# Attention layer stack with layer norm, rotary projection and expert feed-forward

A Trainium2 kernel in raw Bass, and a series of changes to it. Each change is traced through the code, then its result is given.

The kernel keeps 4096 tokens of activations `X` on chip and takes them through `project`, `attend` and `feed_forward`, each a block in which the engines run their own instruction streams. `project` and `feed_forward` walk eight chunks of 512 tokens in pairs through `chunk_pairs`, normalising on the vector engine, transposing and multiplying on the tensor engine, and alternating buffers by `p`. `project` splits queries and keys into three BF16 parts that the sync engine stores to `qk_parts`; `attend` walks four batches and four head quads by step lists from `quad_steps`, with PSUM slots counted by `a_ready` and `a_free`. `feed_forward` routes each token by its largest logits and adds weighted outputs of eight experts to `X`. Counting semaphores order the engines against each other, and initial increments stand for buffers that are free at the start.

## The inputs

The reference program's inputs, by name, type and shape:

~~~text
L0_attn_a_x: float32 [4, 1024, 128]
L0_attn_a_w_qkv: float32 [128, 384]
L0_attn_a_w_proj: float32 [128, 128]
L0_attn_b_wq: float32 [128, 128]
L0_attn_b_bq: float32 [128]
L0_attn_b_wk: float32 [128, 128]
L0_attn_b_bk: float32 [128]
L0_attn_b_wv: float32 [128, 128]
L0_attn_b_bv: float32 [128]
L0_attn_b_wo: float32 [128, 128]
L0_attn_b_bo: float32 [128]
L0_attn_b_rot_cos: float32 [512, 4]
L0_attn_b_rot_sin: float32 [512, 4]
L0_ffn_router_w: float32 [8, 128]
L0_ffn_w1_all: float32 [8, 128, 128]
L0_ffn_w2_all: float32 [8, 128, 128]
~~~

## The kernel

This version passes the check below. Parts that the changes do not touch are left out, as marked.

~~~python
from contextlib import ExitStack
import numpy as np
import concourse.bass as bass
from concourse import mybir
F32 = mybir.dt.float32
BF16 = mybir.dt.bfloat16
U32 = mybir.dt.uint32
ALU = mybir.AluOpType
ACT = mybir.ActivationFunctionType
AX = mybir.AxisListType
P = 128
BATCH, T, C = 4, 1024, 128
HEADS = 16
D = C // HEADS
TOKENS = BATCH * T
TILES = TOKENS // P
CHUNK = 512
CT = CHUNK // P
CHUNKS = TOKENS // CHUNK
EXPERTS = 8
EPS = 1e-5
SCALE = float(np.float32(D) ** np.float32(-0.5))
PARTS = 3
MROW = 96
KROWS = MROW + PARTS
QUAD = 4
QUADS = HEADS // QUAD
KB = T // P
HT = T // HEADS
VW = D + 1
NEG = -1.0e30
SCORE_SLOTS = 4
WEIGHT_GROUPS = 2
MAX_SLOTS = 2
def flat(n):
    return slice(n * C, (n + 1) * C)
def apart(engine, passed):
    engine.sem_inc(passed, 1)
def layer_norm_stats(nc, sb, sem, X, mv, rstd):
    stats = sb("stats", [P, TILES, 6], F32)
    std = sb("std", [P, TILES], F32)
    stats_done = sem("stats_done")
    aggr_done = sem("aggr_done")
    var_ready = sem("var_ready")
    std_ready = sem("std_ready")
    rstd_ready = sem("rstd_ready")
    def vector_part(dve):
        with dve.Fori(0, TILES // 4) as i:
            for u in range(4):
                dve.bn_stats(stats[:, bass.ds(i * 4 + u, 1), :],
                             X[:, bass.ds(i * (4 * C) + u * C, C)]).then_inc(stats_done, 1)
        dve.wait_ge(stats_done, TILES)
        for t in range(TILES):
            dve.bn_aggr(mv[:, t, :], stats[:, t, :]).then_inc(aggr_done, 1)
        dve.wait_ge(aggr_done, TILES)
        dve.tensor_scalar(std[:, :], mv[:, :, 1], EPS, None, ALU.add).then_inc(var_ready, 1)
        dve.wait_ge(std_ready, 1)
        dve.reciprocal(rstd[:, :], std[:, :]).then_inc(rstd_ready, 1)
        dve.wait_ge(rstd_ready, 1)
    def scalar_part(act):
        act.wait_ge(var_ready, 1)
        act.activation(std[:, :], std[:, :], ACT.Sqrt).then_inc(std_ready, 1)
    return vector_part, scalar_part
def chunk_pairs(engine, steps):
    with engine.Fori(0, CHUNKS // 2 - 1) as i:
        for p in range(2):
            steps(i, p, False)
    for p in range(2):
        steps(CHUNKS // 2 - 1, p, p == 1)
def project(nc, outer, name, X, W, V, qk_parts, ident):
    rope = "q_turned" in W
    sides = ["q", "q_turned", "k", "k_turned"] if rope else ["q", "k"]
    NJ = len(sides)
    FULL_FROM = 0 if rope else 2
    STORES = 16 * 2 * PARTS
    with ExitStack() as ctx:
        def sb(n, shape, dt):
            return ctx.enter_context(nc.sbuf_tensor(f"{name}_{n}", shape, dt))
        def psum(n, shape, dt=F32):
            return ctx.enter_context(nc.psum_tensor(f"{name}_{n}", shape, dt))
        def sem(n):
            return outer.enter_context(nc.semaphore(f"{name}_{n}"))
        mv = sb("mv", [P, TILES, 2], F32)
        rstd = sb("rstd", [P, TILES], F32)
        xn = sb("xn", [P, 2, CHUNK], F32)
        xT = sb("xT", [P, 2, CHUNK], F32)
        full = sb("full", [P, 2, 2, CHUNK], F32)
        turned = sb("turned", [P, 2, 2, CHUNK], F32)
        rest = sb("rest", [P, 2, 2, CHUNK], F32)
        parts = sb("parts", [P, 2, 2, PARTS * CHUNK], BF16)
        psT = psum("psT", [P, CHUNK])
        psJ = psum("psJ", [P, NJ, CHUNK])
        psV = psum("psV", [P, 2, CHUNK])
        stats_vector, stats_scalar = layer_norm_stats(nc, sb, sem, X, mv, rstd)
        normed = sem("normed")
        transposed = sem("transposed")
        xT_ready = sem("xT_ready")
        projected = sem("projected")
        taken = sem("taken")
        v_ready = sem("v_ready")
# ... lines 101 to 104 left out
        part2 = sem("part2")
        part3 = sem("part3")
        stored = [sem(f"stored{p}") for p in range(2)]
        block = ctx.enter_context(nc.Block())
        @block.sync
        def _(sp):
            def steps(i, p, last):
                sp.wait_ge(part3, i * 4 + (2 * p + 2 + 4))
                for s in range(2):
                    for r in range(PARTS):
                        src = parts[:, p, s, r * CHUNK:(r + 1) * CHUNK]
                        if rope:
                            dst = qk_parts[s][r][:, bass.ds(i * (2 * CHUNK) + p * CHUNK, CHUNK)]
                        else:
                            dst = qk_parts[s][r].rearrange("h p t -> p h t")[
                                :, bass.ds(i * (2 * CHUNK // HT) + p * (CHUNK // HT), CHUNK // HT), :]
                            src = src.rearrange("p (h t) -> p h t", t=HT)
                        sp.dma_start(dst, src).then_inc(stored[p], 16)
            chunk_pairs(sp, steps)
            for p in range(2):
                sp.wait_ge(stored[p], STORES * (CHUNKS // 2))
        @block.gpsimd
        def _(pool):
            pool.sem_inc(part3, 4)
            def steps(i, p, last):
                for s in range(2):
                    pool.wait_ge(rest1, i * 4 + (2 * p + s + 1))
                    pool.wait_ge(part2, i * 4 + (2 * p + s + 1))
                    pool.tensor_tensor(parts[:, p, s, 2 * CHUNK:3 * CHUNK], rest[:, p, s, :],
                                       parts[:, p, s, CHUNK:2 * CHUNK], ALU.subtract).then_inc(part3, 1)
            chunk_pairs(pool, steps)
        @block.scalar
        def _(act):
            if rope:
                act.sem_inc(v_stored, 2)
            stats_scalar(act)
            def copy_xT(i, p):
                act.wait_ge(transposed, i * 2 + (p + 1 + 2))
                act.wait_ge(v_ready, i * 2 + (p + 1))
                act.copy(xT[:, p, :], psT[:, :]).then_inc(xT_ready, 1)
            copy_xT(0, 0)
            def steps(i, p, last):
                if not last:
                    copy_xT(i if p == 0 else i + 1, 1 - p)
                act.wait_ge(stored[p], i * STORES)
                for s in range(2):
                    act.wait_ge(full_ready, i * 4 + (2 * p + s + 1 + FULL_FROM))
                    act.copy(parts[:, p, s, 0:CHUNK], full[:, p, s, :]).then_inc(part1, 1)
                for s in range(2):
                    act.wait_ge(rest1, i * 4 + (2 * p + s + 1))
                    act.copy(parts[:, p, s, CHUNK:2 * CHUNK], rest[:, p, s, :]).then_inc(part2, 1)
                if rope:
                    act.wait_ge(v_ready, i * 2 + (p + 1 + 2))
                    act.copy(V[:, bass.ds(i * 128 + p * 64, 64), 0:D],
                             psV[:, p, :].rearrange("p (a d) -> p a d", d=D)).then_inc(v_stored, 1)
            chunk_pairs(act, steps)
# ... lines 161 to 176 left out
            def steps(i, p, last):
                if not last:
                    norm(i if p == 0 else i + 1, 1 - p)
                for s in range(2):
                    dve.wait_ge(part3, i * 4 + (2 * p + s + 1))
                    if rope:
                        half = slice(p * CHUNK, (p + 1) * CHUNK)
                        for w, (to, table) in enumerate(((full, W["cos"]), (turned, W["sin"]))):
                            dve.wait_ge(projected, i * (2 * NJ) + (NJ * p + 2 * s + w + 1))
                            dve.tensor_tensor(to[:, p, s, :], psJ[:, 2 * s + w, :], table[:, half],
                                              ALU.mult).then_inc(taken, 1)
                        dve.wait_ge(taken, i * (2 * NJ) + (NJ * p + 2 * s + 2 + NJ))
                        dve.tensor_tensor(full[:, p, s, :], full[:, p, s, :], turned[:, p, s, :],
                                          ALU.add).then_inc(full_ready, 1)
                    else:
                        dve.wait_ge(projected, i * (2 * NJ) + (NJ * p + s + 1))
                        if s == 0:
                            dve.tensor_scalar(full[:, p, s, :], psJ[:, s, :], W["gain"], W["gain_bq"],
                                              ALU.mult, ALU.add).then_inc(full_ready, 1)
                        else:
                            dve.tensor_scalar(full[:, p, s, :], psJ[:, s, :], W["bk"], None,
                                              ALU.add).then_inc(full_ready, 1)
                for s in range(2):
                    dve.wait_ge(part1, i * 4 + (2 * p + s + 1))
                    dve.tensor_tensor(rest[:, p, s, :], full[:, p, s, :], parts[:, p, s, 0:CHUNK],
                                      ALU.subtract).then_inc(rest1, 1)
                if not rope:
                    dve.wait_ge(v_ready, i * 2 + (p + 1 + 2))
                    dve.tensor_tensor(V[:, bass.ds(i * 128 + p * 64, 64), 0:D],
                                      psV[:, p, :].rearrange("p (a d) -> p a d", d=D),
                                      W["bv"].rearrange("p (a d) -> p a d", d=D), ALU.add).then_inc(v_stored, 1)
            chunk_pairs(dve, steps)
        @block.tensor
        def _(pe):
            pe.sem_inc(transposed, 2)
            pe.sem_inc(v_ready, 2)
            def transpose(i, p, copied):
                pe.wait_ge(normed, i * 8 + (4 * p + 4))
                if copied:
                    pe.wait_ge(xT_ready, i * 2 + p)
                for u in range(CT):
                    last = pe.transpose(psT[:, flat(u)], xn[:, p, flat(u)], ident)
                last.then_inc(transposed, 1)
            transpose(0, 0, False)
            def steps(i, p, last):
                pe.wait_ge(xT_ready, i * 2 + (p + 1))
                if not last:
                    transpose(i if p == 0 else i + 1, 1 - p, True)
                for w, side in enumerate(sides):
                    if rope:
                        pe.wait_ge(taken, i * (2 * NJ) + (NJ * p + w + 1))
                    else:
                        pe.wait_ge(full_ready, i * 4 + (2 * p + w + 1))
                    pe.matmul(psJ[:, w, :], W[side], xT[:, p, :], start=True, stop=True).then_inc(projected, 1)
                pe.wait_ge(v_stored, i * 2 + (p + 1))
                if rope:
                    for u in range(CT):
                        mm = pe.matmul(psV[:, p, flat(u)], xT[:, p, flat(u)], W["v"], start=True, stop=True)
                else:
                    wv = W["v"].rearrange("c (kb g d) -> c g kb d", g=2, d=D)
                    for h in range(CHUNK // HT):
                        for g in range(2):
                            mm = pe.matmul(psV[g * HT:(g + 1) * HT, p, h * HT:(h + 1) * HT],
                                           xT[:, p, h * HT:(h + 1) * HT], wv[:, g], start=True, stop=True)
                mm.then_inc(v_ready, 1)
            chunk_pairs(pe, steps)
def feed_forward(nc, outer, name, X, W, ident, out_dma):
    with ExitStack() as ctx:
        def sb(n, shape, dt):
            return ctx.enter_context(nc.sbuf_tensor(f"{name}_{n}", shape, dt))
        def psum(n, shape, dt=F32):
            return ctx.enter_context(nc.psum_tensor(f"{name}_{n}", shape, dt))
        def sem(n):
            return outer.enter_context(nc.semaphore(f"{name}_{n}"))
        HS, YS = 3, 2
# ... lines 252 to 265 left out
        chosen = sb("chosen", [P, 2, CT, EXPERTS], F32)
        weight = sb("weight", [P, 2, CT * EXPERTS], F32)
        psT = psum("psT", [P, CHUNK])
        psR = psum("psR", [P, CHUNK])
        psH = psum("psH", [P, HS, CHUNK])
        psY = psum("psY", [P, YS, CHUNK])
        stats_vector, stats_scalar = layer_norm_stats(nc, sb, sem, X, mv, rstd)
        normed = sem("normed")
        transposed = sem("transposed")
        xT_ready = sem("xT_ready")
        routed = sem("routed")
        gate_step = sem("gate_step")
        GATE_STEPS = 21
        gap_ready = sem("gap_ready")
        egap_ready = sem("egap_ready")
        h_ready = sem("h_ready")
        relued = sem("relued")
        hidden_ready = sem("hidden_ready")
        y_ready = sem("y_ready")
        added = sem("added")
        out_stored = sem("out_stored")
        passed = sem("passed")
        block = ctx.enter_context(nc.Block())
        if out_dma is not None:
            @block.sync
            def _(sp):
                def steps(i, p, last):
                    sp.wait_ge(added, i * (2 * EXPERTS * CT) + ((p + 1) * EXPERTS * CT + CT * YS))
                    out_dma(sp, i, p, out_stored)
                chunk_pairs(sp, steps)
                sp.wait_ge(out_stored, 32 * CHUNKS)
        @block.scalar
        def _(act):
            act.sem_inc(relued, HS)
            act.sem_inc(hidden_ready, 2)
            stats_scalar(act)
            def copy_xT(i, p):
                act.wait_ge(transposed, i * 2 + (p + 1 + 2))
                act.wait_ge(y_ready, i * (2 * EXPERTS) + EXPERTS * p)
                act.copy(xT[:, p, :], psT[:, :]).then_inc(xT_ready, 1)
            copy_xT(0, 0)
            def steps(i, p, last):
                act.wait_ge(gap_ready, i * 2 + (p + 1))
                act.activation(egap[:, :], gap[:, :], ACT.Exp).then_inc(egap_ready, 1)
                for e in range(EXPERTS):
                    n = EXPERTS * p + e
                    act.wait_ge(h_ready, i * (2 * EXPERTS) + (n + 1))
                    act.wait_ge(hidden_ready, i * (2 * EXPERTS) + (n + 1))
                    act.activation(relu[:, e % 2, :], psH[:, e % HS, :], ACT.Relu).then_inc(relued, 1)
                    act.wait_ge(relued, i * (2 * EXPERTS) + (n + 1 + HS))
                    act.wait_ge(y_ready, i * (2 * EXPERTS) + (n - 1 + EXPERTS))
                    act.activation(hidden[:, e % 2, :], relu[:, e % 2, :], ACT.Square).then_inc(hidden_ready, 1)
                    if e == 5 and not last:
                        copy_xT(i if p == 0 else i + 1, 1 - p)
            chunk_pairs(act, steps)
        @block.vector
        def _(dve):
            dve.sem_inc(added, CT * YS)
            stats_vector(dve)
            def norm(i, p):
                dve.wait_ge(transposed, i * 2 + (p + 1))
                for u in range(CT):
                    t = i * 8 + (4 * p + u)
                    dve.tensor_scalar(xn[:, p, flat(u)], X[:, bass.ds(i * (8 * C) + (4 * p + u) * C, C)],
                                      mv[:, bass.ds(t, 1), 0], rstd[:, bass.ds(t, 1)],
                                      ALU.subtract, ALU.mult).then_inc(normed, 1)
            norm(0, 0)
            def steps(i, p, last):
                base = i * (2 * GATE_STEPS) + GATE_STEPS * p
                at_step = 0
                def wide(x):
                    return x.unsqueeze(2).broadcast_to([P, CT, EXPERTS])
                dve.wait_ge(routed, i * 2 + (p + 1))
                dve.tensor_copy(logits[:, :, :], psR[:, 0:CT * EXPERTS].rearrange("p (u e) -> p u e", e=EXPERTS)
                                ).then_inc(gate_step, 1)
                dve.wait_ge(gate_step, base + 1)
                apart(dve, passed)
                for u in range(CT):
                    dve.max(top[:, u, :], logits[:, u, :]).then_inc(gate_step, 1)
                dve.wait_ge(gate_step, base + 5)
                dve.tensor_tensor(gap[:, :], top[:, :, 1], top[:, :, 0], ALU.subtract).then_inc(gap_ready, 1)
                for u in range(CT):
                    dve.max_index(top_at[:, u, :], top[:, u, :], logits[:, u, :]).then_inc(gate_step, 1)
# ... lines 349 to 366 left out
                                  chosen[:, 0, :, :], chosen[:, 1, :, :], ALU.add).then_inc(gate_step, 4)
                if not last:
                    norm(i if p == 0 else i + 1, 1 - p)
                dve.wait_ge(gate_step, base + GATE_STEPS)
                for e in range(EXPERTS):
                    n = EXPERTS * p + e
                    dve.wait_ge(y_ready, i * (2 * EXPERTS) + (n + 1 + EXPERTS))
                    for u in range(CT):
                        if e > 0 and u == 0:
                            dve.wait_ge(added, i * (2 * EXPERTS * CT) + (n * CT + CT * YS))
                        x = X[:, bass.ds(i * (8 * C) + (4 * p + u) * C, C)]
                        w = weight[:, p, u * EXPERTS + e:u * EXPERTS + e + 1]
                        dve.scalar_tensor_tensor(x, psY[:, e % YS, flat(u)], w, x, ALU.mult, ALU.add
                                                 ).then_inc(added, 1)
            chunk_pairs(dve, steps)
        @block.tensor
        def _(pe):
            pe.sem_inc(transposed, 2)
            pe.sem_inc(y_ready, EXPERTS)
            def transpose(i, p, copied):
                pe.wait_ge(normed, i * 8 + (4 * p + 4))
                if copied:
                    pe.wait_ge(xT_ready, i * 2 + p)
                for u in range(CT):
                    last = pe.transpose(psT[:, flat(u)], xn[:, p, flat(u)], ident)
                last.then_inc(transposed, 1)
            transpose(0, 0, False)
            def steps(i, p, last):
                def outputs(e):
                    n = EXPERTS * p + e
                    pe.wait_ge(hidden_ready, i * (2 * EXPERTS) + (n + 1 + 2))
                    pe.wait_ge(added, i * (2 * EXPERTS * CT) + (n * CT + CT))
                    for u in range(CT):
                        mm = pe.matmul(psY[:, e % YS, flat(u)], hidden[:, e % 2, flat(u)], W["w2"][:, e, :],
                                       start=True, stop=True)
                    mm.then_inc(y_ready, 1)
                pe.wait_ge(xT_ready, i * 2 + (p + 1))
                for u in range(CT):
                    mm = pe.matmul(psR[:, u * EXPERTS:(u + 1) * EXPERTS], xT[:, p, flat(u)], W["router"],
                                   start=True, stop=True)
                mm.then_inc(routed, 1)
                for e in range(EXPERTS):
                    n = EXPERTS * p + e
                    pe.wait_ge(relued, i * (2 * EXPERTS) + (n + (2 if e < HS else 1)))
                    pe.matmul(psH[:, e % HS, :], W["w1"][:, e, :], xT[:, p, :], start=True, stop=True
                              ).then_inc(h_ready, 1)
                    if e >= 1:
                        outputs(e - 1)
                    if e == 3 and not last:
                        transpose(i if p == 0 else i + 1, 1 - p, True)
                outputs(EXPERTS - 1)
            chunk_pairs(pe, steps)
def quad_steps(causal, has_previous, has_next):
    groups = [(h, kb) for h in range(2) for kb in range(4 * (h + 1) if causal else KB)]
    maxima = max_units(causal) if has_next else []
    units = QUAD * len(groups)
    first_half = QUAD * sum(h == 0 for h, _ in groups)
    steps, emitted, all_at = [], 0, None
    for g, (h, kb) in enumerate(groups):
        for j in range(QUAD):
            s = QUAD * g + j
            steps.append(("scores", h, kb, j))
            want = min(len(maxima), -(-len(maxima) * (s + 1) * 100 // (units * 84)))
            while emitted < want:
                steps.append(("max", maxima[emitted]))
                emitted += 1
            if has_next and all_at is None and emitted == len(maxima):
                all_at = s
            if all_at is not None and s == all_at + 4:
                steps.append(("turn_max",))
            if has_previous and s == 5:
                steps.append(("turn_out", 1, 1))
            if s == first_half + 9:
                steps.append(("turn_out", 0, 0))
        if g >= 1:
            steps.append(("weigh",) + groups[g - 1])
    steps.append(("weigh",) + groups[-1])
    return steps
# ... lines 445 to 453 left out
def attend(nc, outer, name, causal, X, V, qk_parts, w_out, bias_out, ident, ident_bf, mask, x_dram, max_dram):
    with ExitStack() as ctx:
        def sb(n, shape, dt):
            return ctx.enter_context(nc.sbuf_tensor(f"{name}_{n}", shape, dt))
        def psum(n, shape, dt=F32):
            return ctx.enter_context(nc.psum_tensor(f"{name}_{n}", shape, dt))
        def sem(n):
            return outer.enter_context(nc.semaphore(f"{name}_{n}"))
        Q = [sb(f"Q{s}", [P, QUAD * T], BF16) for s in range(QUADS)]
        K = [sb(f"K{s}", [P, QUAD * T], BF16) for s in range(QUADS)]
# ... lines 464 to 477 left out
        NLOAD = 2 * PARTS * PARTS
# ... lines 479 to 491 left out
        rows_stored = sem("rows_stored")
        rows_loaded = sem("rows_loaded")
        inverted = sem("inverted")
        x_stored = sem("x_stored")
        x_loaded = sem("x_loaded")
        x_biased = sem("x_biased")
        passed = sem("passed")
        first_units = max_units(causal)
        plans = [quad_steps(causal, q > 0, True) for q in range(QUADS)]
        last_plan = quad_steps(causal, True, False)
        U = sum(s[0] == "scores" for s in plans[0])
        G = U // QUAD
        G_HALF = 4 if causal else KB
        DIAG = QUAD * KB
        USES = ("max", "turn_max", "turn_out")
        def uses(steps):
            return sum(s[0] in USES for s in steps)
        A_FIRST = len(first_units) + 1
        A_START = [sum(uses(x) for x in plans[:q]) for q in range(QUADS + 1)]
        A_BATCH = A_START[QUADS] + 1 + 4
        assert A_BATCH % MAX_SLOTS == 0 and U % (QUAD * WEIGHT_GROUPS) == 0 and U % SCORE_SLOTS == 0
        def span(buf, rows, j, start, n):
            return buf[0:rows, j * T + start:j * T + start + n]
        def batches(engine, steps):
            with engine.Fori(0, BATCH - 1) as b:
                steps(b, False)
            steps(BATCH - 1, True)
        def a_at(b, q, within=0):
            return b * A_BATCH + (A_FIRST + A_START[q] + within)
        def slot(q, within):
            return (A_FIRST + A_START[q] + within) % MAX_SLOTS
        def plan(q, last):
            return last_plan if last and q == QUADS - 1 else plans[q]
        def following(b, q, by=1):
            return (b if q + by < QUADS else b + 1), (q + by) % QUADS
        block = ctx.enter_context(nc.Block())
        @block.sync
        def _(sp):
            if x_dram is not None:
                sp.dma_start(x_dram.rearrange("(t p) c -> p t c", p=P),
                             X[:, :].rearrange("p (t c) -> p t c", c=C)).then_inc(x_stored, 16)
                sp.wait_ge(x_stored, 16)
                for b in range(BATCH):
                    for g in range(2):
# ... lines 536 to 538 left out
            def load(b, q):
                for s, buf in enumerate((Q[q], K[q])):
                    for i in range(PARTS):
                        for j in range(PARTS):
# ... lines 543 to 550 left out
                            dst = buf[row:row + D, :].rearrange("p (j t) -> p j t", t=T)
                            sp.dma_start(dst, src).then_inc(loaded[q], 16)
            def store_rows(b, q, use):
                sp.wait_ge(a_free, use)
                n = b * QUADS + q
                sp.dma_start(max_dram[q].rearrange("r q p -> (r q) p"),
                             max_rows[0:PARTS * QUAD * KB, q % 2, :]).then_inc(rows_stored, 16)
                sp.wait_ge(rows_stored, n * 16 + 16)
                sp.dma_start(Q[q][MROW:KROWS, :], max_dram[q].rearrange("r q p -> r (q p)")
                             ).then_inc(rows_loaded, 16)
            sp.wait_ge(zeroed, 2 * QUADS)
            load(0, 0)
            load(0, 1)
            store_rows(0, 0, A_FIRST)
            def steps(b, last):
                for q in range(QUADS):
                    if not (last and q >= 2):
                        sp.wait_ge(a_ready, a_at(b, q))
                        load(*following(b, q, 2))
                    if not (last and q == QUADS - 1):
                        turn = plans[q].index(("turn_max",))
                        store_rows(*following(b, q), a_at(b, q, uses(plans[q][:turn + 1])))
            batches(sp, steps)
        @block.gpsimd
        def _(pool):
            def copy_values(b, q):
                if causal:
                    src = V[:, bass.ds(b * P, P), :].rearrange("p (k h) w -> p k h w", h=HEADS)[
                        :, :, QUAD * q:QUAD * (q + 1), :]
                    dst = values[:, q % 2].rearrange("p (k j) w -> p k j w", j=QUAD)
                else:
                    src = V[:, bass.ds(b * P + q * (QUAD * KB), QUAD * KB), :]
                    dst = values[:, q % 2]
                apart(pool, passed)
                pool.tensor_copy(dst, src).then_inc(values_ready, 1)
            def split_maxima(b, q):
                n = b * QUADS + q
                s = q % 2
                pool.wait_ge(neg_ready, n + 1)
                apart(pool, passed)
                pool.tensor_copy(max_parts[:, s, 0, :], neg_max[:, s, :]).then_inc(max_step, 1)
                pool.wait_ge(max_step, n * 5 + 1)
                pool.tensor_tensor(max_rest[:, s, 0, :], neg_max[:, s, :], max_parts[:, s, 0, :],
                                   ALU.subtract).then_inc(max_step, 1)
                pool.wait_ge(max_step, n * 5 + 2)
                apart(pool, passed)
                pool.tensor_copy(max_parts[:, s, 1, :], max_rest[:, s, 0, :]).then_inc(max_step, 1)
                pool.wait_ge(max_step, n * 5 + 3)
                pool.tensor_tensor(max_parts[:, s, 2, :], max_rest[:, s, 0, :], max_parts[:, s, 1, :],
                                   ALU.subtract).then_inc(max_step, 2)
            if x_dram is not None:
                pool.wait_ge(x_loaded, 16 * 2 * BATCH)
                with pool.Fori(0, TOKENS // CHUNK) as i:
                    x = X[:, bass.ds(i * CHUNK, CHUNK)].rearrange("p (t c) -> p t c", c=C)
                    pool.tensor_tensor(x, x, bias_out.unsqueeze(1).broadcast_to([P, CT, C]), ALU.add
                                       ).then_inc(x_biased, 1)
            copy_values(0, 0)
            split_maxima(0, 0)
            def steps(b, last):
                for q in range(QUADS):
                    if not (last and q == QUADS - 1):
                        pool.wait_ge(c_done, b * (QUADS * G) + (q * G + WEIGHT_GROUPS))
                        copy_values(*following(b, q))
                    unit = reduced = 0
                    for step in plan(q, last):
                        if step[0] == "scores":
                            _, h, kb, j = step
                            if causal and kb >= 4 * h:
                                pool.wait_ge(exp_done, b * (QUADS * U) + (q * U + unit + 1 + SCORE_SLOTS))
                                apart(pool, passed)
                                w = weights[:, unit % (4 * WEIGHT_GROUPS), 0:P]
                                pool.affine_select(out=w, in_=w, pattern=[[1, P]], compare_op=ALU.is_ge,
                                                   fill=0.0, base=0, channel_multiplier=-1).then_inc(masked, 1)
                            unit += 1
                        if step[0] == "max":
                            reduced += 1
                            if reduced == len(first_units):
                                split_maxima(*following(b, q))
            batches(pool, steps)
        @block.scalar
        def _(act):
            act.sem_inc(exp_done, SCORE_SLOTS)
            act.sem_inc(out_copied, 2)
            def copy_out(b, q, h, last):
                act.wait_ge(c_done, b * (QUADS * G) + (q * G + (G if h else G_HALF) + WEIGHT_GROUPS))
                steps = plan(q, last)
                act.wait_ge(a_ready, a_at(b, q, uses(steps[:steps.index(("turn_out", 1, 1)) + 1])
                                          if h and q else 0))
                act.copy(out_T[:, h, :], psO[:, h, :]).then_inc(out_copied, 1)
            def steps(b, last):
                for q in range(QUADS):
                    unit = 0
                    for step in plan(q, last):
                        if step[0] != "scores":
                            continue
                        _, h, kb, j = step
                        n0 = max(0, P * kb - CHUNK * h) if causal else 0
                        n = CHUNK - n0
                        act.wait_ge(b_ready, b * (QUADS * U) + (q * U + unit + 1))
                        if j == 0:
                            act.wait_ge(c_done, b * (QUADS * G) + (q * G + unit // QUAD + 1))
                        act.activation(weights[:, unit % (4 * WEIGHT_GROUPS), 0:n],
                                       psB[:, unit % SCORE_SLOTS, 0:n], ACT.Exp, scale=SCALE
                                       ).then_inc(exp_done, 1)
                        if unit == QUAD * G_HALF + 5:
                            copy_out(b, q, 0, last)
                        if unit == 1 and q > 0:
                            copy_out(b, q - 1, 1, last)
                        unit += 1
                copy_out(b, QUADS - 1, 1, last)
            batches(act, steps)
        @block.vector
        def _(dve):
            for buf in Q + K:
                dve.memset(buf[:, :].bitcast(U32), 0).then_inc(zeroed, 1)
            for n, buf in enumerate(K):
                dve.wait_ge(zeroed, QUADS + n + 1)
                dve.memset(buf[MROW:KROWS, :], 1.0).then_inc(ones_set, 1)
            dve.memset(psO[:, :, :], 0.0).then_inc(ones_set, 1)
            dve.memset(maxima[:, :, :, :], NEG).then_inc(ones_set, 1)
            dve.wait_ge(ones_set, QUADS + 2)
            def reduce(ready, where, q, unit):
                j, qt, half, n, _ = unit
                dve.wait_ge(a_ready, ready)
                dve.tensor_reduce(maxima[:, q % 2, j * KB + qt, half:half + 1], psA[:, where, 0:n], AX.X,
                                  ALU.max).then_inc(a_free, 1)
# ... lines 677 to 680 left out
            def copy_rows(ready, where, q):
                dve.wait_ge(a_ready, ready)
                dve.tensor_copy(max_rows[0:PARTS * QUAD * KB, q % 2, :],
                                psA[0:PARTS * QUAD * KB, where, 0:P // 2].bitcast(BF16)).then_inc(a_free, 1)
            def normalise(b, q, h, ready, where):
                dve.wait_ge(a_ready, ready)
                y = psA[:, where, :].rearrange("p (t j w) -> p t j w", t=CT, j=QUAD)
                dve.reciprocal(inverse[:, h, :, :], y[:, :, :, D]).then_inc(inverted, 1)
# ... lines 689 to 698 left out
            def steps(b, last):
                for q in range(QUADS):
                    use = reduced = 0
                    for step in plan(q, last):
                        if step[0] not in USES:
                            continue
                        ready, where = a_at(b, q, use + 1), slot(q, use)
                        use += 1
                        if step[0] == "max":
                            reduce(ready, where, (q + 1) % QUADS, step[1])
                            reduced += 1
                            if reduced == len(first_units):
                                negate((q + 1) % QUADS, ready)
                        elif step[0] == "turn_max":
                            copy_rows(ready, where, (q + 1) % QUADS)
                        else:
                            normalise(b, q - step[2], step[1], ready, where)
                q = QUADS - 1
                normalise(b, q, 1, a_at(b, q, use + 1), slot(q, use))
                use += 1
                for h in range(2):
                    dve.wait_ge(a_ready, a_at(b, q, use + 1))
                    dve.tensor_copy(out_nT[:, h, :], psA[:, slot(q, use), :]).then_inc(a_free, 1)
                    use += 1
                for h in range(2):
                    dve.wait_ge(a_ready, a_at(b, q, use + 1))
                    if x_dram is not None:
                        dve.wait_ge(x_biased, TOKENS // CHUNK)
                    x = X[:, bass.ds(b * T + h * CHUNK, CHUNK)]
                    dve.tensor_tensor(x, x, psA[:, slot(q, use), :], ALU.add).then_inc(a_free, 1)
                    use += 1
            batches(dve, steps)
        @block.tensor
        def _(pe):
            pe.sem_inc(c_done, WEIGHT_GROUPS)
            def maximum(q, unit, where):
# ... lines 735 to 737 left out
                if diagonal:
                    mm = pe.matmul(psA[:, where, n - P:n], ident_bf, mask, start=False, stop=True)
                mm.then_inc(a_ready, 1)
            def turn_max(q, where, n):
                pe.wait_ge(max_step, n * 5 + 5)
                pe.transpose(psA[:, where, 0:P // 2].bitcast(BF16)[0:PARTS * QUAD * KB, :],
                             max_parts[:, q % 2].rearrange("p r m -> p (r m)"), ident_bf).then_inc(a_ready, 1)
            pe.wait_ge(ones_set, QUADS + 2)
            pe.wait_ge(loaded[0], 16 * NLOAD)
# ... lines 747 to 752 left out
            def steps(b, last):
                for q in range(QUADS):
# ... lines 755 to 760 left out
                    for step in plan(q, last):
                        if step[0] in USES:
                            pe.wait_ge(a_free, a_at(b, q, use + 1 - MAX_SLOTS))
                            where = slot(q, use)
                            use += 1
# ... lines 766 to 798 left out
                def free_bank():
                    pe.wait_ge(a_free, a_at(b, q, use + 1 - MAX_SLOTS))
                    return slot(q, use)
                turn_out((b * QUADS + q) * 2 + 2, 1, free_bank())
                use += 1
                for h in range(2):
                    pe.wait_ge(a_free, a_at(b, q, uses(plan(q, last)) + 1))
                    where = free_bank()
                    for u in range(CT):
                        mm = pe.transpose(psA[:, where, flat(u)], out_n[:, CT * h + u, :], ident)
                    mm.then_inc(a_ready, 1)
                    use += 1
                for h in range(2):
                    pe.wait_ge(a_free, a_at(b, q, use - 1))
                    where = free_bank()
                    for u in range(CT):
                        mm = pe.matmul(psA[:, where, flat(u)], out_nT[:, h, flat(u)], w_out,
                                       start=True, stop=True)
                    mm.then_inc(a_ready, 1)
                    use += 1
            def turn_out(copied, h, where):
                pe.wait_ge(out_copied, copied + 2)
                for u in range(CT):
                    mm = pe.transpose(psA[:, where, flat(u)], out_T[:, h, flat(u)], ident)
                mm.then_inc(a_ready, 1)
            batches(pe, steps)
def x_order(dram, b, g):
    return dram.rearrange("(b t k g) c -> b g t k c", b=BATCH, t=HT, k=KB)[b, g]
def layer(nc, x, w_qkv, w_proj, wq_t, bq, wk_t, bk, wv_t, bv, wo_t, bo, rot_cos, rot_sin, router_t, w1, w2,
          rope_cos, rope_sin, identity, causal_mask, iota, out):
    qk_a = [nc.dram_tensor(f"{n}_parts_a", (PARTS, C, TOKENS), BF16, kind="Internal").ap() for n in "qk"]
    qk_b = [nc.dram_tensor(f"{n}_parts_b", (PARTS, BATCH * HEADS, C, HT), BF16, kind="Internal").ap() for n in "qk"]
    max_dram = nc.dram_tensor("max_rows_dram", (QUADS, PARTS, QUAD * KB, P), BF16, kind="Internal").ap()
    x_dram = nc.dram_tensor("x_dram", (TOKENS, C), F32, kind="Internal").ap()
    with ExitStack() as ctx:
        def sb(n, shape, dt=F32):
            return ctx.enter_context(nc.sbuf_tensor(n, shape, dt))
        def sem(n):
            return ctx.enter_context(nc.semaphore(n))
        X = sb("X", [P, TILES * C])
        V = sb("V", [P, TILES * HEADS, VW])
# ... lines 840 to 860 left out
        LOADS = [(X[:, :].rearrange("p (t c) -> p t c", c=C), x.rearrange("b (t p) c -> p (b t) c", p=P)),
# ... lines 862 to 867 left out
        with nc.Block() as block:
            @block.sync
            def _(sp):
                for to, of in LOADS:
                    sp.dma_start(to, of).then_inc(in_loaded, 16)
            @block.vector
            def _(dve):
                dve.memset(V[:, :, D:VW], 1.0).then_inc(prepared, 1)
                dve.wait_ge(in_loaded, 16 * len(LOADS))
                dve.tensor_copy(ident_bf[:, :], ident[:, :]).then_inc(prepared, 1)
                dve.tensor_copy(mask_bf[:, :], mask[:, :]).then_inc(prepared, 1)
                for s in range(2):
                    w = wqkv[:, s * C:(s + 1) * C].rearrange("c (h d) -> c h d", d=D)
                    dve.tensor_scalar(turned[:, s, :, 0:D // 2], w[:, :, D // 2:D], -1.0, None, ALU.mult
                                      ).then_inc(prepared, 1)
                    dve.tensor_copy(turned[:, s, :, D // 2:D], w[:, :, 0:D // 2]).then_inc(prepared, 1)
                dve.tensor_tensor(squares[:, :], cols[:, 2:4], cols[:, 2:4], ALU.mult).then_inc(prepared, 1)
                dve.wait_ge(prepared, 8)
                dve.tensor_tensor(gains[:, 0:1], squares[:, 0:1], squares[:, 1:2], ALU.add).then_inc(prepared, 1)
                dve.wait_ge(prepared, 9)
                dve.tensor_tensor(gains[:, 1:2], gains[:, 0:1], cols[:, 0:1], ALU.mult).then_inc(prepared, 1)
# ... lines 889 to 902 left out
        attend(nc, ctx, "ab", False, X, V, qk_b, wb[:, 3, :], bo_sb[:, :], ident[:, :], ident_bf[:, :],
               mask_bf[:, :], x_dram, max_dram)
        def store(sp, i, p, signal):
            for g in range(2):
                rows = out.rearrange("b (t k g) c -> g t b k c", t=HT, k=KB)[g][:, bass.ds(i, 1), 4 * p:4 * p + 4, :]
                sp.dma_start(rows, X[g * HT:(g + 1) * HT, bass.ds(i * T + p * CHUNK, CHUNK)]
                             .rearrange("p (o k c) -> p o k c", o=1, c=C)).then_inc(signal, 16)
        feed_forward(nc, ctx, "fb", X, experts, ident[:, :], store)
def kernel(**inputs):
    import concourse.bacc as _bacc
    from concourse.bass_utils import run_bass_kernel_spmd as _run
    def a(name):
        return np.asarray(inputs[name])
# ... lines 916 to 921 left out
    by_feature = np.tile(np.repeat(freqs, 2, axis=-1).T, (HEADS, 1))
# ... lines 923 to 925 left out
    arrays = {
# ... lines 927 to 947 left out
        "iota": np.tile(np.arange(EXPERTS, dtype=np.float32), (P, CT)),
# ... lines 949 to 951 left out
    args = [nc.dram_tensor(f"in_{n}", v.shape, mybir.dt.from_np(v.dtype), kind="ExternalInput").ap()
            for n, v in arrays.items()]
    out = nc.dram_tensor("out", (BATCH, T, C), F32, kind="ExternalOutput").ap()
# ... lines 955 to 958 left out
~~~

## The check

Each version is built for the chip and then run in the instruction-level simulator with its race detector on. The run must end, and the outputs must be finite and agree with the reference within bounds. A version can fail by a data race (a PSUM bank conflict among them), a semaphore race, a deadlock, NaN or inf, wrong values, a read of memory that it has not written, or a refusal by the build. The simulator fills memory that was never written with NaN and refuses most reads of bytes that still belong to an earlier tile.

## Change 1, to the kernel above

~~~diff
--- before.py
+++ after.py
@@ -301,7 +301,7 @@
             stats_scalar(act)
             def copy_xT(i, p):
                 act.wait_ge(transposed, i * 2 + (p + 1 + 2))
-                act.wait_ge(y_ready, i * (2 * EXPERTS) + EXPERTS * p)
+                act.wait_ge(y_ready, i * (2 * EXPERTS) + (EXPERTS * p + 1))
                 act.copy(xT[:, p, :], psT[:, :]).then_inc(xT_ready, 1)
             copy_xT(0, 0)
             def steps(i, p, last):
~~~

The change raises by one the count of `y_ready` that `copy_xT` in `feed_forward` waits for before it writes `xT[:, p, :]`. Two things are to be checked: whether the tensor engine can reach each raised `y_ready` count without needing the `xT` copy that waits for it, and whether the first call, `copy_xT(0, 0)`, is satisfied by `pe.sem_inc(y_ready, EXPERTS)` alone.

The tensor engine seeds `y_ready` with `EXPERTS` = 8, and each `outputs(e)` adds one, eight per chunk. With chunks numbered m = 2i + p, `copy_xT` for chunk m waits for 8m + 1, the count after the first output of chunk m − 1. For m of 1 or more the scalar engine makes the call during chunk m − 1, at `e == 5`, after its wait for `n - 1 + EXPERTS`, which is 8(m − 1) + 12 and already above 8m + 1. The tensor engine reaches those outputs with `xT` of chunk m − 1; its `transpose` at `e == 3` asks `xT_ready` only for m, the copy of chunk m − 1. No raised count needs the copy that waits for it.

`copy_xT(0, 0)` asks for 1. `pe.sem_inc(y_ready, EXPERTS)` supplies 8 with no wait ahead of it. The call's other wait, `transposed` at 3, is met by the seed of 2 and `transpose(0, 0, False)`, which skips `xT_ready`. Every call proceeds, and the higher count still covers the reads of chunk m − 2.

Verdict: it passes the check.

Result: the version passed the check.

## Change 2, to the kernel above

~~~diff
--- before.py
+++ after.py
@@ -34,8 +34,8 @@
 MAX_SLOTS = 2
 def flat(n):
     return slice(n * C, (n + 1) * C)
-def apart(engine, passed):
-    engine.sem_inc(passed, 1)
+def settled(engine, signal):
+    engine.wait_ge(signal, 1)
 def layer_norm_stats(nc, sb, sem, X, mv, rstd):
     stats = sb("stats", [P, TILES, 6], F32)
     std = sb("std", [P, TILES], F32)
@@ -60,7 +60,7 @@
     def scalar_part(act):
         act.wait_ge(var_ready, 1)
         act.activation(std[:, :], std[:, :], ACT.Sqrt).then_inc(std_ready, 1)
-    return vector_part, scalar_part
+    return vector_part, scalar_part, rstd_ready
 def chunk_pairs(engine, steps):
     with engine.Fori(0, CHUNKS // 2 - 1) as i:
         for p in range(2):
@@ -91,7 +91,7 @@
         psT = psum("psT", [P, CHUNK])
         psJ = psum("psJ", [P, NJ, CHUNK])
         psV = psum("psV", [P, 2, CHUNK])
-        stats_vector, stats_scalar = layer_norm_stats(nc, sb, sem, X, mv, rstd)
+        stats_vector, stats_scalar, rstd_ready = layer_norm_stats(nc, sb, sem, X, mv, rstd)
         normed = sem("normed")
         transposed = sem("transposed")
         xT_ready = sem("xT_ready")
@@ -269,7 +269,7 @@
         psR = psum("psR", [P, CHUNK])
         psH = psum("psH", [P, HS, CHUNK])
         psY = psum("psY", [P, YS, CHUNK])
-        stats_vector, stats_scalar = layer_norm_stats(nc, sb, sem, X, mv, rstd)
+        stats_vector, stats_scalar, rstd_ready = layer_norm_stats(nc, sb, sem, X, mv, rstd)
         normed = sem("normed")
         transposed = sem("transposed")
         xT_ready = sem("xT_ready")
@@ -284,7 +284,6 @@
         y_ready = sem("y_ready")
         added = sem("added")
         out_stored = sem("out_stored")
-        passed = sem("passed")
         block = ctx.enter_context(nc.Block())
         if out_dma is not None:
             @block.sync
@@ -339,7 +338,7 @@
                 dve.tensor_copy(logits[:, :, :], psR[:, 0:CT * EXPERTS].rearrange("p (u e) -> p u e", e=EXPERTS)
                                 ).then_inc(gate_step, 1)
                 dve.wait_ge(gate_step, base + 1)
-                apart(dve, passed)
+                settled(dve, rstd_ready)
                 for u in range(CT):
                     dve.max(top[:, u, :], logits[:, u, :]).then_inc(gate_step, 1)
                 dve.wait_ge(gate_step, base + 5)
@@ -495,7 +494,6 @@
         x_stored = sem("x_stored")
         x_loaded = sem("x_loaded")
         x_biased = sem("x_biased")
-        passed = sem("passed")
         first_units = max_units(causal)
         plans = [quad_steps(causal, q > 0, True) for q in range(QUADS)]
         last_plan = quad_steps(causal, True, False)
@@ -581,19 +579,19 @@
                 else:
                     src = V[:, bass.ds(b * P + q * (QUAD * KB), QUAD * KB), :]
                     dst = values[:, q % 2]
-                apart(pool, passed)
+                settled(pool, zeroed)
                 pool.tensor_copy(dst, src).then_inc(values_ready, 1)
             def split_maxima(b, q):
                 n = b * QUADS + q
                 s = q % 2
                 pool.wait_ge(neg_ready, n + 1)
-                apart(pool, passed)
+                settled(pool, zeroed)
                 pool.tensor_copy(max_parts[:, s, 0, :], neg_max[:, s, :]).then_inc(max_step, 1)
                 pool.wait_ge(max_step, n * 5 + 1)
                 pool.tensor_tensor(max_rest[:, s, 0, :], neg_max[:, s, :], max_parts[:, s, 0, :],
                                    ALU.subtract).then_inc(max_step, 1)
                 pool.wait_ge(max_step, n * 5 + 2)
-                apart(pool, passed)
+                settled(pool, zeroed)
                 pool.tensor_copy(max_parts[:, s, 1, :], max_rest[:, s, 0, :]).then_inc(max_step, 1)
                 pool.wait_ge(max_step, n * 5 + 3)
                 pool.tensor_tensor(max_parts[:, s, 2, :], max_rest[:, s, 0, :], max_parts[:, s, 1, :],
@@ -617,7 +615,7 @@
                             _, h, kb, j = step
                             if causal and kb >= 4 * h:
                                 pool.wait_ge(exp_done, b * (QUADS * U) + (q * U + unit + 1 + SCORE_SLOTS))
-                                apart(pool, passed)
+                                settled(pool, zeroed)
                                 w = weights[:, unit % (4 * WEIGHT_GROUPS), 0:P]
                                 pool.affine_select(out=w, in_=w, pattern=[[1, P]], compare_op=ALU.is_ge,
                                                    fill=0.0, base=0, channel_multiplier=-1).then_inc(masked, 1)
@@ -631,10 +629,9 @@
         def _(act):
             act.sem_inc(exp_done, SCORE_SLOTS)
             act.sem_inc(out_copied, 2)
-            def copy_out(b, q, h, last):
+            def copy_out(b, q, h):
                 act.wait_ge(c_done, b * (QUADS * G) + (q * G + (G if h else G_HALF) + WEIGHT_GROUPS))
-                steps = plan(q, last)
-                act.wait_ge(a_ready, a_at(b, q, uses(steps[:steps.index(("turn_out", 1, 1)) + 1])
+                act.wait_ge(a_ready, a_at(b, q, uses(plans[q][:plans[q].index(("turn_out", 1, 1)) + 1])
                                           if h and q else 0))
                 act.copy(out_T[:, h, :], psO[:, h, :]).then_inc(out_copied, 1)
             def steps(b, last):
@@ -653,11 +650,11 @@
                                        psB[:, unit % SCORE_SLOTS, 0:n], ACT.Exp, scale=SCALE
                                        ).then_inc(exp_done, 1)
                         if unit == QUAD * G_HALF + 5:
-                            copy_out(b, q, 0, last)
+                            copy_out(b, q, 0)
                         if unit == 1 and q > 0:
-                            copy_out(b, q - 1, 1, last)
+                            copy_out(b, q - 1, 1)
                         unit += 1
-                copy_out(b, QUADS - 1, 1, last)
+                copy_out(b, QUADS - 1, 1)
             batches(act, steps)
         @block.vector
         def _(dve):
~~~

The change replaces `apart`'s increments of `passed` with `settled` waits on `rstd_ready` or `zeroed`, and makes `copy_out` count uses from `plans[q]` in every batch. Two things are to be checked: whether `rstd_ready` and `zeroed` reach 1 independently of the work behind each `settled`, and whether `copy_out`'s `a_ready` count in the last batch is reached without needing the `out_copied` increment it precedes.

`vector_part` ends with its own `dve.wait_ge(rstd_ready, 1)`, so `rstd_ready` is 1 before the gating begins. In `attend` the vector engine's block opens with memsets that each add 1 to `zeroed`, with no wait ahead of them. Both signals reach 1 without the work behind `settled`, so those waits pass.

In batch 3, quad 3, the other engines follow `last_plan`, whose `maxima` list is empty. Its uses are `turn_out` for `(1, 1)` and for `(0, 0)`, so after the step loop `a_ready` stands at `a_at(3, 3, 2)`. `copy_out(3, 3, 1)` now counts in `plans[3]`. A quad has `QUAD * KB` = 32 `(j, qt)` maxima, hence at least 32 units, and by `s == 5` with at most 64 score steps `want` is at least 4. The wait is therefore for `a_at(3, 3, 5)` or more.

The tensor engine's next increment is in the `turn_out` after the loop, which waits for `out_copied` at 30 + 2 + 2 = 34: the seed 2 plus all 32 copies. The 32nd is the copy behind the scalar engine's wait. Each waits for the other: a deadlock.

Verdict: it deadlocks.

Result: the version deadlocked.

~~~text
DeadlockException: Deadlock detected!
simulate(): machine quiescent with 23 timeline(s) still parked — deadlock:
  core 0 I-3785: parked on SemWait { wait: SyncWait { sync_type: semaphore, id: 128, ant_name: Some("aa_a_ready"), wait_mode: sem_ge_imm, wait_value: Some(834), wait_reg: None }, receive_overhead_ns: 8 }
  core 0 I-5176: parked on SemWait { wait: SyncWait { sync_type: semaphore, id: 128, ant_name: Some("aa_a_ready"), wait_mode: sem_ge_imm, wait_value: Some(828), wait_reg: None }, receive_overhead_ns: 7 }
  core 0 I-5178: parked on DeviceAcquire { device: Engine { engine: DVE, component: WAIT_STAGE }, role: OTHER, parts: DeviceParts { mask: 65535, mode: 0 } }
  core 0 I-5179: parked on DeviceAcquire { device: Engine { engine: DVE, component: WAIT_STAGE }, role: OTHER, parts: DeviceParts { mask: 65535, mode: 0 } }
[cut]
~~~

## Change 3, on top of change 1

~~~diff
--- before.py
+++ after.py
@@ -108,6 +108,8 @@
         block = ctx.enter_context(nc.Block())
         @block.sync
         def _(sp):
+            for p in range(2):
+                sp.sem_inc(stored[p], 16)
             def steps(i, p, last):
                 sp.wait_ge(part3, i * 4 + (2 * p + 2 + 4))
                 for s in range(2):
@@ -146,7 +148,7 @@
             def steps(i, p, last):
                 if not last:
                     copy_xT(i if p == 0 else i + 1, 1 - p)
-                act.wait_ge(stored[p], i * STORES)
+                act.wait_ge(stored[p], i * STORES + 16)
                 for s in range(2):
                     act.wait_ge(full_ready, i * 4 + (2 * p + s + 1 + FULL_FROM))
                     act.copy(parts[:, p, s, 0:CHUNK], full[:, p, s, :]).then_inc(part1, 1)
@@ -276,6 +278,7 @@
         routed = sem("routed")
         gate_step = sem("gate_step")
         GATE_STEPS = 21
+        Y_FROM = EXPERTS + 1
         gap_ready = sem("gap_ready")
         egap_ready = sem("egap_ready")
         h_ready = sem("h_ready")
@@ -313,7 +316,7 @@
                     act.wait_ge(hidden_ready, i * (2 * EXPERTS) + (n + 1))
                     act.activation(relu[:, e % 2, :], psH[:, e % HS, :], ACT.Relu).then_inc(relued, 1)
                     act.wait_ge(relued, i * (2 * EXPERTS) + (n + 1 + HS))
-                    act.wait_ge(y_ready, i * (2 * EXPERTS) + (n - 1 + EXPERTS))
+                    act.wait_ge(y_ready, i * (2 * EXPERTS) + (n - 1 + Y_FROM))
                     act.activation(hidden[:, e % 2, :], relu[:, e % 2, :], ACT.Square).then_inc(hidden_ready, 1)
                     if e == 5 and not last:
                         copy_xT(i if p == 0 else i + 1, 1 - p)
@@ -370,7 +373,7 @@
                 dve.wait_ge(gate_step, base + GATE_STEPS)
                 for e in range(EXPERTS):
                     n = EXPERTS * p + e
-                    dve.wait_ge(y_ready, i * (2 * EXPERTS) + (n + 1 + EXPERTS))
+                    dve.wait_ge(y_ready, i * (2 * EXPERTS) + (n + 1 + Y_FROM))
                     for u in range(CT):
                         if e > 0 and u == 0:
                             dve.wait_ge(added, i * (2 * EXPERTS * CT) + (n * CT + CT * YS))
@@ -382,7 +385,7 @@
         @block.tensor
         def _(pe):
             pe.sem_inc(transposed, 2)
-            pe.sem_inc(y_ready, EXPERTS)
+            pe.sem_inc(y_ready, Y_FROM)
             def transpose(i, p, copied):
                 pe.wait_ge(normed, i * 8 + (4 * p + 4))
                 if copied:
~~~

The change starts each `stored[p]` with 16 from the sync engine, adds 16 to the scalar engine's wait on it, and moves `y_ready`'s initial count and two of its waits to `Y_FROM`. Two things are to be checked: whether `copy_xT`'s `y_ready` wait covers every earlier read of `xT[:, p, :]`, and whether the closing `sp.wait_ge(stored[p], ...)` implies that all stores to `qk_parts` have landed.

`y_ready` starts at `Y_FROM` = 9 and gains 8 per chunk. In the version it starts from, `copy_xT` waits for 8m + 1, m being 2i + p, so 8(m − 1) outputs are done: all of chunk m − 2, the last chunk to read that half of `xT`. Its `outputs(EXPERTS - 1)` comes after the chunk's `router` and `w1` matmuls, and matmuls complete in program order, so the reads are over. The waits before `ACT.Square` and before the vector engine's additions rise by the same 1 as the seed.

Each `stored[p]` holds 16 before any store, and 24 stores add 384, in all 400. The scalar engine's last wait, at `i` = 3, is for 288 + 16 = 304, which proves 18 stores complete. Six remain for the closing wait to cover. That wait asks `stored[0]` for `STORES * (CHUNKS // 2)` = 384, which is 304 + 80: five of the six satisfy it, and so do other choices of five. The count does not say which store is missing. The sync engine can leave the block while a store to `qk_parts` is in flight, and the wait is a semaphore race.

Verdict: it fails with a semaphore race.

Result: the version failed with a semaphore race.

~~~text
SemaphoreRace: SP (I-172) waits for semaphore $119 pa_stored0 >= 384, which can be met by SP (I-158) (incremented it to 320), SP (I-159) (incremented it to 336), SP (I-160) (incremented it to 352), SP (I-161) (incremented it to 368), SP (I-162) (incremented it to 384) and also by SP (I-159) (incremented it to 336), SP (I-160) (incremented it to 352), SP (I-161) (incremented it to 368), SP (I-162) (incremented it to 384), SP (I-163) (incremented it to 400): on hardware the wait may pass after either.
~~~
